# A change to a kernel

A Trainium2 kernel in raw Bass. Each change is traced through the code before it is run; then its result is given, and at the end why.

## The inputs

From the reference program:

~~~python
kernel_name = 'mk_gps_d1_gnn_r8_30fe5f'
~~~

The reference program's inputs, by name, type and shape:

~~~text
x: float32 [12500, 256]
src: int32 [212500]
dst: int32 [212500]
edge_weight: float32 [212500]
L0_gnn_weight_l: float32 [256, 256]
L0_gnn_bias_l: float32 [256]
L0_gnn_weight_r: float32 [256, 256]
L0_gnn_bias_r: float32 [256]
L0_mix_Wqkv: float32 [256, 768]
L0_mix_Wproj: float32 [256, 256]
L0_mix_bproj: float32 [256]
L0_mix_ln_g: float32 [256]
L0_mix_ln_b: float32 [256]
L0_mix_Wg1: float32 [256, 64]
L0_mix_bg1: float32 [64]
L0_mix_Wg2: float32 [64, 256]
L0_mix_bg2: float32 [256]
L0_ffn_gamma: float32 [256]
L0_ffn_beta: float32 [256]
L0_ffn_Wr: float32 [256, 8]
L0_ffn_br: float32 [8]
L0_ffn_W1: float32 [8, 256, 512]
L0_ffn_b1: float32 [8, 512]
L0_ffn_W2: float32 [8, 512, 256]
L0_ffn_b2: float32 [8, 256]
~~~

## The kernel

This version passes the check below. Parts that the changes do not touch are left out, as marked.

~~~python
from contextlib import ExitStack
import numpy as np
# ... lines 3 to 8 stand in the diff
ACT = mybir.ActivationFunctionType
AX_X = mybir.AxisListType.X
P = 128
N, D = 12500, 256
E = 212500
NH, HD = 8, 32
GH = 64
NE, HID = 8, 512
EPS = 1e-5
TILES = -(-N // P)
LAST = N - (TILES - 1) * P
PAIRS = TILES // 2
NPAD = TILES * P
# ... lines 22 to 27 stand in the diff
ETILES = CHUNKS // P
EFULL = E // P
NACC = 4
TRASH = NPAD
AGG_ROWS = NPAD + P
assert TILES % 2 == 0 and CHUNKS % P == 0 and CHUNK_GROUP % NACC == 0
CAP = 2 * P
BLOCKS = -(-NPAD // CAP) + NE - 1
BLOCKS += BLOCKS % 2
REGION = NPAD + CAP
# ... lines 38 to 40 left out
def build(nc, t, scratch, out):
    with ExitStack() as ctx:
        def sb(name, shape, dt=F32):
            return ctx.enter_context(nc.sbuf_tensor(name, shape, dt))
        def sem(name):
            return ctx.enter_context(nc.semaphore(name))
        ident = sb("ident", [P, P])
        prior = sb("prior", [P, P])
        trash = sb("trash", [P, 1])
        iota8 = sb("iota8", [P, NE])
        lower = sb("lower", [P, P])
        iotaq = sb("iotaq", [P, BLOCKS])
        nodes = sb("nodes", [P, TILES])
        base = sb("base", [P, 2 * NE])
        run = sb("run", [P, 2 * NE])
        offset = sb("offset", [1, 2, BLOCKS], I32)[:].rearrange("p m q -> p (m q)")
        expert = sb("expert", [1, 2, BLOCKS], I32)[:].rearrange("p m q -> p (m q)")
        ones = sb("ones", [P, P])
# ... lines 59 to 86 stand in the diff
        s_pool = sem("setup_pool")
        s_flt = sem("setup_flt")
        s_turn = sem("setup_turn")
        s_taken = sem("setup_taken")
        s_zeroed = sem("setup_zeroed")
        s_tail = sem("setup_tail")
        dram = {"src": t["src"], "dst": t["dst"], "wt": t["edge_weight"]}
        block = ctx.enter_context(nc.Block())
# ... lines 95 to 103 stand in the diff
                sp.dma_start(raw[k][0:rest_rows, full_tiles, :],
# ... lines 105 to 116 stand in the diff
            nc.vector.memset(raw["src"][:, full_tiles, :], 0).then_inc(s_clear, 1)
# ... lines 118 to 135 stand in the diff
            nc.gpsimd.iota(prior[:], pattern=[[0, P]], base=TRASH, channel_multiplier=1,
                           allow_small_or_imprecise_dtypes=True).then_inc(s_pool, 1)
            nc.gpsimd.iota(trash[:], pattern=[[0, 1]], base=TRASH, channel_multiplier=1,
                           allow_small_or_imprecise_dtypes=True)
            nc.gpsimd.affine_select(out=lower[:], in_=ones[:], compare_op=ALU.is_ge, fill=0.0, base=-1,
                                    pattern=[[1, P]], channel_multiplier=-1)
            nc.gpsimd.iota(iotaq[:], pattern=[[1, BLOCKS]], base=0, channel_multiplier=0,
                           allow_small_or_imprecise_dtypes=True)
            nc.gpsimd.iota(nodes[:], pattern=[[P, TILES]], base=0, channel_multiplier=1,
                           allow_small_or_imprecise_dtypes=True)
            for a in (base, run):
                nc.gpsimd.iota(a[:], pattern=[[0, 2], [REGION, NE]], base=0, channel_multiplier=0,
# ... lines 148 to 163 stand in the diff
                    n += 1
def first(i):
    return isinstance(i, int) and i == 0
def norm_phase(nc, t, scratch, psum, ident, gscale, kmax, wk):
    with ExitStack() as ctx:
        def sb(name, shape, dt=F32):
            return ctx.enter_context(nc.sbuf_tensor(name, shape, dt))
        def sem(name):
            return ctx.enter_context(nc.semaphore(name))
# ... lines 173 to 201 left out
        T = [psum[0], psum[1]]
        H = [psum[2], psum[3]]
# ... lines 204 to 330 left out
        def _(act):
            def unload(i, s):
# ... lines 333 to 338 left out
                nc.scalar.copy(xnT[:, s, :, :].rearrange("p a c -> p (a c)"), T[s][:, 0:D]).then_inc(s_xT, 1)
            def emit(i, s):
# ... lines 341 to 344 left out
                nc.scalar.copy(hrow[:, s, :], H[s][:, 0:D]).then_inc(s_h, 1)
# ... lines 346 to 355 left out
            with act.Fori(1, PAIRS) as i:
# ... lines 357 to 359 left out
                unload(i, 1)
                emit(i, 0)
# ... lines 362 to 392 stand in the diff
        wproj = sb("wproj", [P, HALF, D])
        wr = sb("wr", [P, HALF, D])
# ... lines 395 to 440 left out
        s_p = sem("m_projected")
        s_x1 = sem("m_x1")
# ... lines 443 to 448 stand in the diff
            return a.rearrange("(a p) -> p a", p=P)
        def row(a):
            return a.rearrange("(a n) -> a n", a=1)
        def pair_rows(a, i):
            return a[bass.ds(i * 2 * P, 2 * P), :].rearrange("(a p) d -> p a d", p=P)
# ... lines 454 to 460 left out
        WEIGHTS = 16 * len(weights)
        @block.sync
# ... lines 463 to 468 stand in the diff
                    sp.wait_ge(s_gt, n - 1)
                at = bass.ds(i * 2 * P + s * P, P)
                sp.dma_start(xr[:, s, :], scratch["xn"][at, :]).then_inc(s_x2[s], 16)
                sp.dma_start(xT[:, s, :, :].rearrange("p a c -> p (a c)"), scratch["xnT"][at, :]).then_inc(s_x2[s], 16)
            def load_pair(i, last=False):
                sp.dma_start(xT[:].rearrange("p s a c -> p s (a c)"), pair_rows(scratch["xnT"], i)).then_inc(s_x3, 16)
                if last:
                    sp.dma_start(xr[:, 0, :], t["x"][(TILES - 2) * P:(TILES - 1) * P, :]).then_inc(s_x3, 16)
                    sp.dma_start(xr[0:LAST, 1, :], t["x"][(TILES - 1) * P:N, :]).then_inc(s_x3, 16)
                else:
                    sp.dma_start(xr[:], pair_rows(t["x"], i)).then_inc(s_x3, 16)
# ... lines 480 to 524 stand in the diff
            group(GROUPS - 1, last=True)
            for r in range(NACC):
# ... lines 527 to 534 stand in the diff
                                    ALU.max).then_inc(s_prep, 1)
            dve.wait_ge(s_w, WEIGHTS)
            for a in range(HALF):
                nc.vector.tensor_scalar(wg1s[:, a, :], wg1[:, a, :], lng[:, a:a + 1], None, ALU.mult)
                nc.vector.tensor_scalar(lnb_all[:, a, :], ones[:], lnb[:, a:a + 1], None, ALU.mult)
            nc.vector.tensor_scalar(bg2h[:], bg2[:], 0.5, None, ALU.mult)
            nc.vector.tensor_tensor(bsum[:], brows[:, 0, :], brows[:, 1, :], ALU.add).then_inc(s_prep, 1)
            dve.wait_ge(s_prep, 3)
            nc.vector.tensor_tensor(bsum[:], bsum[:], brows[:, 2, :], ALU.add).then_inc(s_prep, 1)
            dve.wait_ge(s_pprep, 2)
            nc.vector.tensor_scalar(nmax[:], psum[5][0:1, 0:D], -1.0, None, ALU.mult).then_inc(s_prep, 1)
# ... lines 546 to 571 stand in the diff
                    dve.wait_ge(s_ge, i)
                for s in range(2):
                    last = nc.vector.scalar_tensor_tensor(out=hp[:, s, :], in0=psum[4][:, s * GH:(s + 1) * GH],
                                                          scalar=gscale[:, bass.ds(2 * i + s, 1)], in1=hbias[:],
                                                          op0=ALU.mult, op1=ALU.add)
                last.then_inc(s_hp, 1)
            def gate_apply(i):
                dve.wait_ge(s_th, i + 1)
                dve.wait_ge(s_op, i + 1)
                if not first(i):
                    dve.wait_ge(s_p, i)
                nc.vector.scalar_tensor_tensor(out=oT[:].rearrange("p a c -> p (a c)"),
                                               in0=tg[:].rearrange("p a c -> p (a c)"), scalar=1.0,
                                               in1=psum[6][:, :], op0=ALU.add, op1=ALU.mult).then_inc(s_o, 1)
            def residual(i, last=False):
                dve.wait_ge(s_p, i + 1)
                dve.wait_ge(s_x3, 32 * (i + 1) + 16 * last)
                if not first(i):
                    dve.wait_ge(s_x1st, 16 * i)
# ... lines 591 to 603 stand in the diff
            dve.wait_ge(s_gt, TILES)
            nc.vector.tensor_copy(GTs[:].rearrange("p a n -> p (a n)"), psum[5][:, :]).then_inc(s_cv, 1)
# ... lines 606 to 626 left out
        def _(pe):
# ... lines 628 to 638 left out
            nc.tensor.matmul(psum[6][:, 0:GH], ones[0:1, :], bg1[:], start=False, stop=True)
            for a in range(HALF):
                for b in range(HALF):
                    last = nc.tensor.transpose(psum[7][:, a * D + b * P:a * D + (b + 1) * P],
# ... lines 643 to 663 stand in the diff
                if not (first(i) and s == 0):
                    pe.wait_ge(s_ek, n)
                for a in range(HALF):
                    nc.tensor.matmul(psum[4][:, 0:D], xT[:, s, a, :], wk[:, a, :], start=(a == 0), stop=False)
                nc.tensor.matmul(psum[4][:, 0:D], ones[0:1, :], nmax[:], start=False, stop=True).then_inc(s_k, 1)
# ... lines 669 to 679 left out
            def gate_hidden(i, last):
                pe.wait_ge(s_x3, 32 * (i + 1) + 16 * last)
                if not first(i):
                    pe.wait_ge(s_hgt, i)
                for s in range(2):
                    for a in range(HALF):
                        mm = nc.tensor.matmul(psum[4][:, s * GH:(s + 1) * GH], xT[:, s, a, :], wg1s[:, a, :],
                                              start=(a == 0), stop=(a == HALF - 1))
                mm.then_inc(s_hg, 1)
            def gate_turn(i):
                pe.wait_ge(s_ge, i + 1)
                pe.nop(nofuse=True)
                for s in range(2):
                    mm = nc.tensor.transpose(psum[4][0:GH, (s + 1) * P:(s + 2) * P], hg[:, s, :], ident[:])
                mm.then_inc(s_ht, 1)
            def gate_out(i):
# ... lines 696 to 701 left out
                mm.then_inc(s_gp, 1)
# ... lines 703 to 708 left out
                mm.then_inc(s_op, 1)
            def project(i):
# ... lines 711 to 713 left out
                for s in range(2):
# ... lines 715 to 717 left out
                    for a in range(HALF):
# ... lines 719 to 739 stand in the diff
            group(LASTP, context_steps(LASTP, last=True))
            pe.wait_ge(s_cv, 2)
            for a in range(HALF):
                for b in range(HALF):
                    mm = nc.tensor.matmul(psum[4][:, a * D:(a + 1) * D], GTs[:, b, a * P:(a + 1) * P], wv[:, b, :],
                                          start=(b == 0), stop=(b == HALF - 1))
            mm.then_inc(s_ctx, 1)
            pe.wait_ge(s_cv, 3)
            for a in range(HALF):
                for b in range(HALF):
                    mm = nc.tensor.matmul(psum[7][:, a * D:(a + 1) * D], wqT[:, b, a * P:(a + 1) * P], cm[:, b, :],
                                          start=(b == 0), stop=(b == HALF - 1))
            mm.then_inc(s_ctx, 1)
            pe.wait_ge(s_cv, 4)
            group(PAIRS, mix_steps(0))
# ... lines 755 to 770 stand in the diff
                if not first(i):
                    act.wait_ge(s_gt, n - 1)
                nc.scalar.activation(ek[:, s, :], psum[4][:, 0:D], ACT.Exp).then_inc(s_ek, 1)
            def gelu(i):
                act.wait_ge(s_hp, i + 1)
                if not first(i):
                    act.wait_ge(s_ht, i)
                nc.scalar.activation(hg[:], hp[:], ACT.Gelu).then_inc(s_ge, 1)
            def gelu_out(i):
                act.wait_ge(s_ht, i + 1)
                if not first(i):
                    act.wait_ge(s_gp, i)
                nc.scalar.copy(hgT[:].rearrange("p s c -> p (s c)"), psum[4][0:GH, P:3 * P]).then_inc(s_hgt, 1)
            def tanh(i):
                act.wait_ge(s_gp, i + 1)
                if not first(i):
                    act.wait_ge(s_o, i)
                for a in range(HALF):
                    last = nc.scalar.activation(tg[:, a, :], psum[5][:, a * D:(a + 1) * D], ACT.Tanh,
# ... lines 790 to 802 stand in the diff
            with act.Fori(1, PAIRS) as g:
                group(g, exp_steps(g))
            group(PAIRS, mix_steps(0))
            with act.Fori(1, PAIRS) as i:
# ... lines 807 to 812 stand in the diff
    body(1, 0)
    body(1, 1)
    with engine.Fori(2, PAIRS // 2) as k:
# ... lines 816 to 823 left out
def route_phase(nc, t, scratch, psum, ident, ones, zeros, iota8, lower, run, nodes):
    with ExitStack() as ctx:
        def sb(name, shape, dt=F32):
            return ctx.enter_context(nc.sbuf_tensor(name, shape, dt))
        def sem(name):
            return ctx.enter_context(nc.semaphore(name))
# ... lines 830 to 857 left out
        s_sum = sem("r_sum")
# ... lines 859 to 872 left out
        T = [psum[0], psum[1]]
# ... lines 874 to 1087 left out
        def sb(name, shape, dt=F32):
            return ctx.enter_context(nc.sbuf_tensor(name, shape, dt))
        def sem(name):
            return ctx.enter_context(nc.semaphore(name))
# ... lines 1092 to 1109 left out
            def step(ins):
                done[0] += 1
                ins.then_inc(s_v, 1)
                dve.wait_ge(s_v, done[0])
# ... lines 1114 to 1154 left out
def expert_phase(nc, t, scratch, out, psum, ident, offset, expert):
    with ExitStack() as ctx:
        def sb(name, shape, dt=F32):
            return ctx.enter_context(nc.sbuf_tensor(name, shape, dt))
        def sem(name):
            return ctx.enter_context(nc.semaphore(name))
# ... lines 1161 to 1173 left out
        H = [psum[r] for r in range(HC)]
        Y = [psum[HC], psum[HC + 1]]
        T = [psum[6], psum[7]]
# ... lines 1177 to 1188 left out
        s_add = sem("x_added")
# ... lines 1190 to 1297 left out
        def _(dve):
            def body(k, s, m):
                q = 2 * k + s
                dve.wait_ge(s_th, q + 1)
                if not first(k):
                    dve.wait_ge(s_add, 32 * (q - 1))
                nc.vector.tensor_copy(node[:, s], zin[:, s, :, D])
                nc.vector.tensor_scalar(share[:, s], th[:, s], 0.5, 0.5, ALU.mult, ALU.add).then_inc(s_share, 1)
# ... lines 1306 to 1312 left out
                for c in range(2):
                    nc.vector.tensor_scalar(y[:, s, c, :], y[:, s, c, :], share[:, s, c:c + 1], None,
                                            ALU.mult).then_inc(s_y, 1)
            over_blocks(dve, body)
        @block.gpsimd
        def _(pool):
            def body(k, s, m):
                q = 2 * k + s
                for c in range(2):
                    pool.wait_ge(s_y, 2 * q + c + 1)
                    if not (first(k) and s == 0 and c == 0):
                        pool.wait_ge(s_add, 16 * (2 * q + c))
                    pool.nop(nofuse=True)
                    pool.indirect_dma_start(scratch["x1"][:, :],
                                            bass.IndirectOffsetOnAxis(ap=node[:, s, c:c + 1], axis=0),
                                            y[:, s, c, :], None, compute_op=ALU.add).then_inc(s_add, 16)
# ... lines 1329 to 1333 left out
def kernel(**inputs):
# ... lines 1335 to 1339 left out
    arrays, t = {}, {}
    for name in _INS:
# ... lines 1342 to 1351 stand in the diff
    out = nc.dram_tensor("out_0_dram", (N, D), _mybir.dt.float32, kind="ExternalOutput").ap()
    build(nc, t, scratch, out)
    r = _run(nc, [arrays], core_ids=[0])
    return r.results[0]["out_0_dram"]
~~~

## The check

Each version is built for the chip and then run in the instruction-level simulator with its race detector on. The run must end, and the outputs must be finite and agree with the reference within bounds. A version can fail by a data race, a semaphore race, a deadlock, NaN or inf, wrong values, a read of memory that it has not written, or a refusal by the build. The simulator fills memory that was never written with NaN and refuses most reads of bytes that still belong to an earlier tile.

## Change 1, to the kernel above

~~~diff
--- before.py
+++ after.py
@@ -3,6 +3,7 @@
 import concourse.bass as bass
 from concourse import mybir
 F32 = mybir.dt.float32
+BF16 = mybir.dt.bfloat16
 I32 = mybir.dt.int32
 U32 = mybir.dt.uint32
 ALU = mybir.AluOpType
@@ -22,6 +23,8 @@
 HALF = D // P
 HC = HID // P
 CHUNK_GROUP = 16
+WINDOW = 8
+BATCH = 4
 EROWS = -(-E // P)
 GROUPS = -(-EROWS // CHUNK_GROUP)
 CHUNKS = GROUPS * CHUNK_GROUP
@@ -59,28 +62,59 @@
         zeros = sb("zeros", [P, 512])
         gscale = sb("gscale", [P, TILES])
         srcf = sb("srcf", [P, CHUNKS])
+        srchi = sb("srchi", [P, CHUNKS], BF16)
+        srclo = sb("srclo", [P, CHUNKS], BF16)
+        identb = sb("identb", [P, P], BF16)
+        iotaf = sb("iotaf", [P, P])
         wtf = sb("wtf", [P, CHUNKS])
         dsti = sb("dsti", [P, CHUNKS], I32)
+        locf = sb("locf", [P, CHUNKS])
+        base_row = sb("window_base", [1, CHUNKS // WINDOW], I32)
+        general = sb("general_group", [1, GROUPS], I32)
         psum = [ctx.enter_context(nc.psum_tensor(f"bank{i}", [P, 512], F32)) for i in range(8)]
-        setup_phase(nc, ctx, t, scratch, psum, ident, prior, trash, iota8, ones, zeros, srcf, wtf, dsti,
-                    lower, iotaq, nodes, base, run)
+        edges = dict(src=srcf, hi=srchi, lo=srclo, identb=identb, iota=iotaf, weight=wtf, dst=dsti, local=locf,
+                     base=base_row, general=general)
+        setup_phase(nc, ctx, t, scratch, psum, ident, prior, trash, iota8, ones, zeros,
+                    lower, iotaq, nodes, base, run, edges)
         with ExitStack() as mid:
             kmax = mid.enter_context(nc.sbuf_tensor("kmax", [P, D], F32))
             wk = mid.enter_context(nc.sbuf_tensor("wk", [P, HALF, D], F32))
             norm_phase(nc, t, scratch, psum, ident, gscale, kmax, wk)
             edge_mix_phase(nc, t, scratch, psum, ident, prior, trash, ones, zeros, gscale,
-                           srcf, wtf, dsti, kmax, wk)
+                           edges, kmax, wk)
         route_phase(nc, t, scratch, psum, ident, ones, zeros, iota8, lower, run, nodes)
         plan_phase(nc, scratch, iotaq, base, run, offset, expert, trash)
         expert_phase(nc, t, scratch, out, psum, ident, offset, expert)
-def setup_phase(nc, outer, t, scratch, psum, ident, prior, trash, iota8, ones, zeros, srcf, wtf, dsti,
-                lower, iotaq, nodes, base, run):
+def setup_phase(nc, outer, t, scratch, psum, ident, prior, trash, iota8, ones, zeros,
+                lower, iotaq, nodes, base, run, edges):
     with ExitStack() as ctx:
         def sem(name):
             return ctx.enter_context(nc.semaphore(name))
         raw = {k: ctx.enter_context(nc.sbuf_tensor(f"raw_{k}", [P, ETILES, P], dt))
                for k, dt in (("src", I32), ("dst", I32), ("wt", F32))}
-        flt = {k: ctx.enter_context(nc.sbuf_tensor(f"flt_{k}", [P, ETILES, P], F32)) for k in ("src", "dst")}
+        flt = {k: ctx.enter_context(nc.sbuf_tensor(f"flt_{k}", [P, ETILES, P], F32)) for k in ("src", "dst", "loc")}
+        srcf, wtf, dsti, locf = edges["src"], edges["weight"], edges["dst"], edges["local"]
+        def sb(name, shape, dt=F32):
+            return ctx.enter_context(nc.sbuf_tensor(name, shape, dt))
+        raw_end = sb("raw_end", [P, P], I32)
+        flt_end = sb("flt_end", [P, P])
+        low = sb("low", [P, P])
+        high = sb("high", [P, P])
+        wbase = sb("wbase", [P, P // WINDOW])
+        whigh = sb("whigh", [P, P // WINDOW])
+        wfit = sb("wfit", [P, P // WINDOW])
+        gfit = sb("gfit", [P, P // CHUNK_GROUP])
+        wbase_i = sb("wbase_i", [P, P // WINDOW], I32)
+        ggen = sb("ggen", [P, P // CHUNK_GROUP], I32)
+        cbase = sb("cbase", [P, P])
+        cfit = sb("cfit", [P, P])
+        tbase = sb("tbase", [P, P])
+        tfit = sb("tfit", [P, P])
+        tgen = sb("tgen", [P, P])
+        srcint = sb("srcint", [P, CHUNKS], I32)
+        s_win = sem("setup_windows")
+        s_wturn = sem("setup_windows_turned")
+        s_plan = sem("setup_plan_moved")
         s_clear = sem("setup_clear")
         s_load = sem("setup_load")
         s_const = sem("setup_const")
@@ -95,9 +129,10 @@
         full_tiles = EFULL // P
         rest_rows = EFULL - full_tiles * P
         rest = E - EFULL * P
+        WSPAN, WPLAN, WLOCAL = 3, 13, 18
         @block.sync
         def _(sp):
-            sp.wait_ge(s_clear, 4)
+            sp.wait_ge(s_clear, 5)
             for k, a in dram.items():
                 sp.dma_start(raw[k][:, 0:full_tiles, :],
                              a[0:full_tiles * P * P].rearrange("(t c p) -> c t p", c=P, p=P)).then_inc(s_load, 16)
@@ -105,12 +140,23 @@
                              a[full_tiles * P * P:EFULL * P].rearrange("(c p) -> c p", p=P)).then_inc(s_load, 16)
                 sp.dma_start(raw[k][rest_rows:rest_rows + 1, full_tiles, 0:rest],
                              a[EFULL * P:E].rearrange("(a p) -> a p", a=1)).then_inc(s_load, 16)
+            sp.dma_start(raw_end[0:rest_rows, :],
+                         t["dst"][full_tiles * P * P:EFULL * P].rearrange("(c p) -> c p", p=P)).then_inc(s_load, 16)
+            sp.dma_start(raw_end[rest_rows:rest_rows + 1, 0:rest],
+                         t["dst"][EFULL * P:E].rearrange("(a p) -> a p", a=1)).then_inc(s_load, 16)
             for acc in scratch["agg"]:
                 v = acc.rearrange("(a p) d -> p a d", p=P)
                 rows = AGG_ROWS // P
                 for a in range(0, rows, 2):
                     n = min(2, rows - a)
                     sp.dma_start(v[:, a:a + n, :], zeros[:, 0:n * D].rearrange("p (a d) -> p a d", a=n)).then_inc(s_zeroed, 16)
+            sp.wait_ge(s_win, WPLAN)
+            sp.dma_start(scratch["base"].rearrange("(t w) -> t w", t=ETILES), wbase_i[0:ETILES, :]).then_inc(s_plan, 16)
+            sp.dma_start(scratch["general"].rearrange("(t w) -> t w", t=ETILES), ggen[0:ETILES, :]).then_inc(s_plan, 16)
+            sp.wait_ge(s_plan, 32)
+            sp.dma_start(edges["base"][:], scratch["base"].rearrange("(a w) -> a w", a=1)).then_inc(s_plan, 16)
+            sp.dma_start(edges["general"][:], scratch["general"].rearrange("(a w) -> a w", a=1)).then_inc(s_plan, 16)
+            sp.wait_ge(s_plan, 64)
             sp.wait_ge(s_zeroed, 16 * NACC * (-(-(AGG_ROWS // P) // 2)))
         @block.vector
         def _(dve):
@@ -118,18 +164,68 @@
             nc.vector.memset(raw["dst"][:, full_tiles, :], 0).then_inc(s_clear, 1)
             nc.vector.memset(raw["wt"][:, full_tiles, :], 0.0).then_inc(s_clear, 1)
             nc.vector.memset(zeros[:], 0.0).then_inc(s_clear, 1)
+            nc.vector.memset(raw_end[:], NPAD).then_inc(s_clear, 1)
             nc.vector.memset(ones[:], 1.0).then_inc(s_const, 1)
-            dve.wait_ge(s_load, 16 * 9)
+            nc.vector.memset(low[:], 0.0)
+            nc.vector.memset(high[:], 0.0)
+            dve.wait_ge(s_load, 16 * 11)
             nc.vector.tensor_copy(flt["src"][:], raw["src"][:]).then_inc(s_flt, 1)
             nc.vector.tensor_copy(flt["dst"][:], raw["dst"][:]).then_inc(s_flt, 1)
+            nc.vector.tensor_copy(flt_end[:], raw_end[:]).then_inc(s_flt, 1)
+            done = [0]
+            def step(*ins):
+                for i in ins:
+                    i.then_inc(s_win, 1)
+                done[0] += len(ins)
+                dve.wait_ge(s_win, done[0])
+            dve.wait_ge(s_flt, 3)
+            step(nc.vector.tensor_reduce(low[:, 0:full_tiles], flt["dst"][:, 0:full_tiles, :], AX_X, ALU.min),
+                 nc.vector.tensor_reduce(low[:, full_tiles:ETILES], flt_end[:].rearrange("p (a c) -> p a c", a=1), AX_X, ALU.min),
+                 nc.vector.tensor_reduce(high[:, 0:ETILES], flt["dst"][:], AX_X, ALU.max))
+            assert done[0] == WSPAN
+            dve.wait_ge(s_wturn, 2)
+            step(nc.vector.tensor_reduce(wbase[:], psum[4][:, 0:P].rearrange("p (w c) -> p w c", c=WINDOW), AX_X, ALU.min),
+                 nc.vector.tensor_reduce(whigh[:], psum[5][:, 0:P].rearrange("p (w c) -> p w c", c=WINDOW), AX_X, ALU.max))
+            step(nc.vector.tensor_scalar(wbase[:], wbase[:], float(NPAD - P), None, ALU.min))
+            step(nc.vector.tensor_tensor(whigh[:], whigh[:], wbase[:], ALU.subtract),
+                 nc.vector.tensor_copy(wbase_i[:], wbase[:]))
+            step(nc.vector.tensor_scalar(wfit[:], whigh[:], float(P), None, ALU.is_lt))
+            step(nc.vector.tensor_reduce(gfit[:], wfit[:].rearrange("p (g h) -> p g h", h=CHUNK_GROUP // WINDOW), AX_X, ALU.min))
+            step(nc.vector.tensor_scalar(ggen[:], gfit[:], -1.0, 1.0, ALU.mult, ALU.add),
+                 nc.vector.tensor_copy(cbase[:].rearrange("p (w c) -> p w c", c=WINDOW),
+                                       wbase[:].rearrange("p (w a) -> p w a", a=1).to_broadcast([P, P // WINDOW, WINDOW])),
+                 nc.vector.tensor_copy(cfit[:].rearrange("p (g c) -> p g c", c=CHUNK_GROUP),
+                                       gfit[:].rearrange("p (g a) -> p g a", a=1).to_broadcast([P, P // CHUNK_GROUP, CHUNK_GROUP])))
+            assert done[0] == WPLAN
+            dve.wait_ge(s_wturn, 4)
+            step(nc.vector.tensor_copy(tbase[:], psum[4][:, P:2 * P]),
+                 nc.vector.tensor_copy(tfit[:], psum[5][:, P:2 * P]))
+            step(nc.vector.tensor_scalar(tgen[:], tfit[:], -1.0, 1.0, ALU.mult, ALU.add))
+            for i in range(ETILES):
+                last = nc.vector.tensor_scalar(flt["loc"][:, i, :], flt["dst"][:, i, :], tbase[:, i:i + 1], tfit[:, i:i + 1],
+                                               ALU.subtract, ALU.mult)
+            step(last)
+            dve.wait_ge(s_pool, 3)
+            for i in range(ETILES):
+                last = nc.vector.scalar_tensor_tensor(out=flt["loc"][:, i, :], in0=edges["iota"][:], scalar=tgen[:, i:i + 1],
+                                                      in1=flt["loc"][:, i, :], op0=ALU.mult, op1=ALU.add)
+            step(last)
+            assert done[0] == WLOCAL
             n = 0
             for i in range(ETILES):
-                for dst in (srcf, dsti, wtf):
+                for dst in (srcf, dsti, wtf, locf):
                     dve.wait_ge(s_turn, n + 1)
                     nc.vector.tensor_copy(dst[:, i * P:(i + 1) * P], psum[n % 4][:, 0:P]).then_inc(s_taken, 1)
                     n += 1
+            dve.wait_ge(s_taken, n)
+            step(nc.vector.tensor_copy(srcint[:], srcf[:]), nc.vector.tensor_copy(edges["identb"][:], ident[:]))
+            step(nc.vector.tensor_scalar(srcint[:], srcint[:], P - 1, None, ALU.bitwise_and))
+            step(nc.vector.tensor_copy(edges["lo"][:], srcint[:]))
+            step(nc.vector.tensor_tensor(edges["hi"][:], srcf[:], edges["lo"][:], ALU.subtract))
         @block.gpsimd
         def _(pool):
+            nc.gpsimd.iota(edges["iota"][:], pattern=[[1, P]], base=0, channel_multiplier=0,
+                           allow_small_or_imprecise_dtypes=True).then_inc(s_pool, 1)
             pool.wait_ge(s_const, 1)
             nc.gpsimd.affine_select(out=ident[:], in_=ones[:], compare_op=ALU.is_equal, fill=0.0, base=0,
                                     pattern=[[-1, P]], channel_multiplier=1).then_inc(s_const, 1)
@@ -148,16 +244,23 @@
                                allow_small_or_imprecise_dtypes=True)
             nc.gpsimd.iota(iota8[:], pattern=[[1, NE]], base=0, channel_multiplier=0,
                            allow_small_or_imprecise_dtypes=True)
-            pool.wait_ge(s_pool, 1)
+            pool.wait_ge(s_pool, 2)
             nc.gpsimd.affine_select(out=prior[:], in_=prior[:], compare_op=ALU.is_ge, fill=0.0, base=-1,
                                     pattern=[[-1, P]], channel_multiplier=1).then_inc(s_pool, 1)
         @block.tensor
         def _(pe):
             pe.wait_ge(s_const, 2)
             pe.wait_ge(s_flt, 2)
+            pe.wait_ge(s_win, WSPAN)
+            nc.tensor.transpose(psum[4][:, 0:P], low[:], ident[:]).then_inc(s_wturn, 1)
+            nc.tensor.transpose(psum[5][:, 0:P], high[:], ident[:]).then_inc(s_wturn, 1)
+            pe.wait_ge(s_win, WPLAN)
+            nc.tensor.transpose(psum[4][:, P:2 * P], cbase[:], ident[:]).then_inc(s_wturn, 1)
+            nc.tensor.transpose(psum[5][:, P:2 * P], cfit[:], ident[:]).then_inc(s_wturn, 1)
+            pe.wait_ge(s_win, WLOCAL)
             n = 0
             for i in range(ETILES):
-                for a in (flt["src"], flt["dst"], raw["wt"]):
+                for a in (flt["src"], flt["dst"], raw["wt"], flt["loc"]):
                     if n >= 4:
                         pe.wait_ge(s_taken, n - 3)
                     nc.tensor.transpose(psum[n % 4][:, 0:P], a[:, i, :], ident[:]).then_inc(s_turn, 1)
@@ -362,31 +465,37 @@
                 emit(i, 1)
             act.wait_ge(s_fin, 3)
             nc.scalar.activation(gstd[:], gvar[:], ACT.Sqrt).then_inc(s_gstd, 1)
-def edge_mix_phase(nc, t, scratch, psum, ident, prior, trash, ones, zeros, gscale, srcf, wtf, dsti, kmax, wk):
+def edge_mix_phase(nc, t, scratch, psum, ident, prior, trash, ones, zeros, gscale, edges, kmax, wk):
     with ExitStack() as ctx:
         def sb(name, shape, dt=F32):
             return ctx.enter_context(nc.sbuf_tensor(name, shape, dt))
         def sem(name):
             return ctx.enter_context(nc.semaphore(name))
-        scol = sb("scol", [P, CHUNK_GROUP])
+        srcf, wtf, dsti, locf = edges["src"], edges["weight"], edges["dst"], edges["local"]
         gidx = sb("gidx", [P, CHUNK_GROUP], I32)
         sidx = sb("sidx", [P, CHUNK_GROUP], I32)
         rows = sb("rows", [P, CHUNK_GROUP, D])
-        Emat = sb("Emat", [P, 2, P])
-        seen = sb("seen", [P, 2, P])
-        seen_sum = sb("seen_sum", [P, 2])
-        msg = sb("msg", [P, NACC, D])
-        B = [psum[0], psum[1]]
+        pick = sb("pick", [P, 2, BATCH, P])
+        Emat = sb("Emat", [P, 2, BATCH, P])
+        seen = sb("seen", [P, BATCH, P])
+        seen_sum = sb("seen_sum", [P, CHUNK_GROUP])
+        Cmat = sb("Cmat", [P, 2, BATCH, P])
+        msg = sb("msg", [P, 2 * BATCH, D])
+        B, C = psum[0], psum[1]
         M = [psum[2], psum[3]]
         s_gidx = sem("e_gather_rows_known")
-        s_scol = sem("e_targets_staged")
-        s_rows = [sem(f"e_rows_gathered{j}") for j in range(CHUNK_GROUP)]
+        s_rows = [sem(f"e_rows_at_hand{h}") for h in range(2)]
+        HALF_ROWS = 16 * WINDOW
         s_B = sem("e_targets_spread")
-        s_E = sem("e_matrix")
+        s_E = sem("e_matrices")
         s_sidx = sem("e_add_rows_known")
+        s_C = sem("e_combined")
+        s_Cc = sem("e_combined_out")
         s_sum = sem("e_sums")
         s_msg = sem("e_message")
         s_add = [sem(f"e_added{r}") for r in range(NACC)]
+        NB = CHUNK_GROUP // BATCH
+        assert NB == 4 and BATCH == NACC and CHUNK_GROUP == 2 * WINDOW
         wq = sb("wq", [P, HALF, D])
         wqT = sb("wqT", [P, HALF, D])
         wv = sb("wv", [P, HALF, D])
@@ -443,6 +552,10 @@
         s_x1st = sem("m_x1_stored")
         block = ctx.enter_context(nc.Block())
         LASTP = PAIRS - 1
+        def take_steps(steps, *places):
+            for at, what in steps:
+                if at in places:
+                    what()
         def halves(a):
             return a.rearrange("(a p) n -> p a n", p=P)
         def column(a):
@@ -463,6 +576,15 @@
         def _(sp):
             for dst, src in weights:
                 sp.dma_start(dst, src, allow_slow_non_contiguous=True).then_inc(s_w, 16)
+            def load_window(g, h):
+                if not first(g):
+                    sp.wait_ge(s_sum, 2 * NB * (g - 1) + NB * (h + 1))
+                    sp.nop(nofuse=True)
+                gen = sp.value_load(edges["general"][0:1, bass.ds(g, 1)], min_val=0, max_val=1)
+                with sp.If(gen == 0):
+                    at = sp.value_load(edges["base"][0:1, bass.ds(2 * g + h, 1)], min_val=0, max_val=NPAD - P)
+                    sp.dma_start(rows[:, WINDOW * h, :], scratch["h"][bass.ds(at, P), :]).then_inc(s_rows[h], 16)
+                    sp.nop(nofuse=True).then_inc(s_rows[h], HALF_ROWS - 16)
             def load_tile(i, s):
                 n = 2 * i + s
                 if not first(i):
@@ -480,45 +602,61 @@
             def store_pair(i):
                 sp.wait_ge(s_x1, i + 1)
                 sp.dma_start(pair_rows(scratch["x1"], i), x1[:]).then_inc(s_x1st, 16)
+            load_window(0, 0)
+            load_window(0, 1)
             load_tile(0, 0)
             load_tile(0, 1)
+            load_window(1, 0)
             with sp.Fori(1, PAIRS) as i:
                 load_tile(i, 0)
+                load_window(i, 1)
                 load_tile(i, 1)
+                load_window(i + 1, 0)
             sp.wait_ge(s_gt, TILES)
             load_pair(0)
+            def mix_turn(i, last=False):
+                load_window(PAIRS + i, 1)
+                load_window(PAIRS + 1 + i, 0)
+                store_pair(i)
+                load_pair(i + 1, last)
             with sp.Fori(0, LASTP - 1) as i:
-                store_pair(i)
-                load_pair(i + 1)
-            store_pair(LASTP - 1)
-            load_pair(LASTP, last=True)
+                mix_turn(i)
+            mix_turn(LASTP - 1, last=True)
+            load_window(PAIRS + LASTP, 1)
+            load_window(2 * PAIRS, 0)
             store_pair(LASTP)
+            load_window(2 * PAIRS, 1)
+            with sp.Fori(2 * PAIRS + 1, GROUPS) as g:
+                load_window(g, 0)
+                load_window(g, 1)
             sp.wait_ge(s_x1st, 16 * PAIRS)
         @block.gpsimd
         def _(pool):
-            def gather(j):
-                pool.indirect_dma_start(rows[:, j, :], None, scratch["h"][:, :],
-                                        bass.IndirectOffsetOnAxis(ap=gidx[:, j:j + 1], axis=0)).then_inc(s_rows[j], 16)
+            def gather(g, h):
+                gen = pool.value_load(edges["general"][0:1, bass.ds(g, 1)], min_val=0, max_val=1)
+                with pool.If(gen == 1):
+                    pool.wait_ge(s_gidx, 2 * g + h + 1)
+                    pool.nop(nofuse=True)
+                    for j in range(WINDOW * h, WINDOW * (h + 1)):
+                        pool.indirect_dma_start(rows[:, j, :], None, scratch["h"][:, :],
+                                                bass.IndirectOffsetOnAxis(ap=gidx[:, j:j + 1], axis=0)).then_inc(s_rows[h], 16)
             def group(g, last=False):
                 for j in range(CHUNK_GROUP):
-                    n = CHUNK_GROUP * g + j
-                    r = j % NACC
-                    uses = (CHUNK_GROUP // NACC) * g + j // NACC
-                    pool.wait_ge(s_sidx, n + 1)
-                    pool.wait_ge(s_msg, n + 1)
-                    if not (first(g) and j < NACC):
-                        pool.wait_ge(s_add[r], 16 * uses)
+                    b, r = j // BATCH, j % BATCH
+                    if r == 0:
+                        pool.wait_ge(s_sidx, NB * g + b + 1)
+                    if r % 2 == 0:
+                        pool.wait_ge(s_msg, 2 * (NB * g + b) + r // 2 + 1)
+                    if not (first(g) and b == 0):
+                        pool.wait_ge(s_add[r], 16 * (NB * g + b))
                     pool.nop(nofuse=True)
                     pool.indirect_dma_start(scratch["agg"][r][:, :],
                                             bass.IndirectOffsetOnAxis(ap=sidx[:, j:j + 1], axis=0),
-                                            msg[:, r, :], None, compute_op=ALU.add).then_inc(s_add[r], 16)
-                    if not last:
-                        pool.wait_ge(s_gidx, n + CHUNK_GROUP + 1)
-                        pool.nop(nofuse=True)
-                        gather(j)
-            pool.wait_ge(s_gidx, CHUNK_GROUP)
-            for j in range(CHUNK_GROUP):
-                gather(j)
+                                            msg[:, j % (2 * BATCH), :], None, compute_op=ALU.add).then_inc(s_add[r], 16)
+                    if not last and (j + 1) % WINDOW == 0:
+                        gather(g + 1, j // WINDOW)
+            gather(0, 0)
+            gather(0, 1)
             group(0)
             with pool.Fori(1, GROUPS - 1) as g:
                 group(g)
@@ -527,8 +665,7 @@
                 pool.wait_ge(s_add[r], 16 * CHUNKS // NACC)
         @block.vector
         def _(dve):
-            nc.vector.tensor_copy(gidx[:], dsti[:, 0:CHUNK_GROUP]).then_inc(s_gidx, CHUNK_GROUP)
-            nc.vector.tensor_copy(scol[:], srcf[:, 0:CHUNK_GROUP]).then_inc(s_scol, CHUNK_GROUP)
+            nc.vector.tensor_copy(gidx[:], dsti[:, 0:CHUNK_GROUP]).then_inc(s_gidx, 2)
             nc.vector.memset(cm[:], 0.0).then_inc(s_prep, 1)
             dve.wait_ge(s_pprep, 1)
             nc.vector.tensor_reduce(kcol[:], psum[4][:, 0:D].rearrange("p (a c) -> p a c", a=HALF), AX_X,
@@ -546,26 +683,40 @@
             dve.wait_ge(s_pprep, 3)
             nc.vector.tensor_copy(hbias[:], psum[6][:, 0:GH]).then_inc(s_prep, 1)
             nc.vector.tensor_copy(wqT[:].rearrange("p a n -> p (a n)"), psum[7][:, :]).then_inc(s_prep, 1)
-            def edge(g, j, last):
-                n = CHUNK_GROUP * g + j
-                s = j % 2
-                dve.wait_ge(s_B, n + 1)
-                if not (first(g) and j < 2):
-                    dve.wait_ge(s_sum, n - 1)
-                nc.vector.tensor_scalar(Emat[:, s, :], B[s][:, 0:P], srcf[:, bass.ds(n, 1)], wtf[:, bass.ds(n, 1)],
-                                        ALU.is_equal, ALU.mult)
-                nc.vector.scalar_tensor_tensor(out=seen[:, s, :], in0=B[s][:, 0:P], scalar=srcf[:, bass.ds(n, 1)],
-                                               in1=prior[:], op0=ALU.is_equal, op1=ALU.mult,
-                                               accum_out=seen_sum[:, s:s + 1]).then_inc(s_E, 1)
-                dve.wait_ge(s_E, n + 1)
+            def picks(g, b):
+                nb = NB * g + b
+                if not (first(g) and b < 2):
+                    dve.wait_ge(s_C, nb - 1)
+                for q in range(BATCH):
+                    nc.vector.tensor_scalar(pick[:, b % 2, q, :], edges["iota"][:], locf[:, bass.ds(BATCH * nb + q, 1)],
+                                            None, ALU.is_equal)
+            def matrices(g, b):
+                nb = NB * g + b
+                dve.wait_ge(s_B, nb + 1)
+                for q in range(BATCH):
+                    n = bass.ds(BATCH * nb + q, 1)
+                    nc.vector.tensor_scalar(Emat[:, b % 2, q, :], B[:, q * P:(q + 1) * P], srcf[:, n], wtf[:, n],
+                                            ALU.is_equal, ALU.mult)
+                for q in range(BATCH):
+                    last = nc.vector.scalar_tensor_tensor(out=seen[:, q, :], in0=B[:, q * P:(q + 1) * P],
+                                                          scalar=srcf[:, bass.ds(BATCH * nb + q, 1)],
+                                                          in1=prior[:], op0=ALU.is_equal, op1=ALU.mult,
+                                                          accum_out=seen_sum[:, BATCH * b + q:BATCH * b + q + 1])
+                last.then_inc(s_E, 1)
+            def add_rows(g, b, last):
+                nb = NB * g + b
+                dve.wait_ge(s_E, nb + 1)
                 if not first(g):
-                    dve.wait_ge(s_add[j % NACC], 16 * ((CHUNK_GROUP // NACC) * (g - 1) + j // NACC + 1))
-                nc.vector.tensor_scalar(sidx[:, j:j + 1], seen_sum[:, s:s + 1], trash[:, 0:1],
-                                        srcf[:, bass.ds(n, 1)], ALU.min, ALU.max).then_inc(s_sidx, 1)
-                if not last:
-                    nc.vector.tensor_copy(scol[:, j:j + 1], srcf[:, bass.ds(n + CHUNK_GROUP, 1)]).then_inc(s_scol, 1)
-                    dve.wait_ge(s_rows[j], 16 * (g + 1))
-                    nc.vector.tensor_copy(gidx[:, j:j + 1], dsti[:, bass.ds(n + CHUNK_GROUP, 1)]).then_inc(s_gidx, 1)
+                    dve.wait_ge(s_msg, 2 * nb - 2)
+                cols = slice(BATCH * b, BATCH * (b + 1))
+                nc.vector.scalar_tensor_tensor(out=sidx[:, cols], in0=seen_sum[:, cols], scalar=trash[:, 0:1],
+                                               in1=srcf[:, bass.ds(BATCH * nb, BATCH)],
+                                               op0=ALU.min, op1=ALU.max).then_inc(s_sidx, 1)
+                if b % 2 == 1 and not last:
+                    h = b // 2
+                    dve.wait_ge(s_rows[h], HALF_ROWS * (g + 1))
+                    nc.vector.tensor_copy(gidx[:, WINDOW * h:WINDOW * (h + 1)],
+                                          dsti[:, bass.ds(CHUNK_GROUP * (g + 1) + WINDOW * h, WINDOW)]).then_inc(s_gidx, 1)
             def gate_scale(i):
                 dve.wait_ge(s_hg, i + 1)
                 if not first(i):
@@ -591,13 +742,14 @@
                 nc.vector.tensor_tensor(x1[:].rearrange("p a d -> p (a d)"), xr[:].rearrange("p a d -> p (a d)"),
                                         psum[7][:, :], ALU.add).then_inc(s_x1, 1)
             def group(g, steps, last=False):
-                for j in range(CHUNK_GROUP):
-                    edge(g, j, last)
-                    for at, what in steps:
-                        if at == j:
-                            what()
+                for b in range(NB):
+                    picks(g, b)
+                    take_steps(steps, 4 * b)
+                    matrices(g, b)
+                    add_rows(g, b, last)
+                    take_steps(steps, 4 * b + 1, 4 * b + 2, 4 * b + 3)
             def mix_steps(i, last=False):
-                return [(1, lambda: gate_scale(i)), (9, lambda: gate_apply(i)), (13, lambda: residual(i, last))]
+                return [(5, lambda: gate_scale(i)), (12, lambda: gate_apply(i)), (15, lambda: residual(i, last))]
             group(0, [])
             with dve.Fori(1, PAIRS) as g:
                 group(g, [])
@@ -643,21 +795,38 @@
                                                wq[:, b, a * P:(a + 1) * P], ident[:])
             last.then_inc(s_pprep, 1)
             pe.wait_ge(s_prep, 7)
-            def spread(g, j):
-                n = CHUNK_GROUP * g + j
-                pe.wait_ge(s_scol, n + 1)
-                if not (first(g) and j < 2):
-                    pe.wait_ge(s_E, n - 1)
-                nc.tensor.matmul(B[j % 2][:, 0:P], scol[:, j:j + 1].to_broadcast([P, P]), ident[:],
-                                 start=True, stop=True).then_inc(s_B, 1)
-            def message(g, j):
-                n = CHUNK_GROUP * g + j
-                pe.wait_ge(s_rows[j], 16 * (g + 1))
-                pe.wait_ge(s_E, n + 1)
-                if not (first(g) and j < 2):
-                    pe.wait_ge(s_msg, n - 1)
-                nc.tensor.matmul(M[j % 2][:, 0:D], Emat[:, j % 2, :], rows[:, j, :],
-                                 start=True, stop=True).then_inc(s_sum, 1)
+            def spread(g, b):
+                nb = NB * g + b
+                if not (first(g) and b == 0):
+                    pe.wait_ge(s_E, nb)
+                for q in range(BATCH):
+                    for part in (edges["hi"], edges["lo"]):
+                        mm = nc.tensor.matmul(B[:, q * P:(q + 1) * P],
+                                              part[:, bass.ds(BATCH * nb + q, 1)].to_broadcast([P, P]), edges["identb"][:],
+                                              start=part is edges["hi"], stop=part is edges["lo"])
+                mm.then_inc(s_B, 1)
+            def combine(g, b):
+                nb = NB * g + b
+                pe.wait_ge(s_E, nb + 1)
+                if not (first(g) and b == 0):
+                    pe.wait_ge(s_Cc, nb)
+                for q in range(BATCH):
+                    mm = nc.tensor.matmul(C[:, q * P:(q + 1) * P], pick[:, b % 2, q, :], Emat[:, b % 2, q, :],
+                                          start=True, stop=True)
+                mm.then_inc(s_C, 1)
+            def message(g, b, p, gen):
+                nb = NB * g + b
+                h = b // 2
+                if p == 0:
+                    pe.wait_ge(s_rows[h], HALF_ROWS * (g + 1))
+                    pe.wait_ge(s_Cc, nb + 1)
+                if not (first(g) and b == 0):
+                    pe.wait_ge(s_msg, 2 * nb - 1 + p)
+                for q in (2 * p, 2 * p + 1):
+                    slot = WINDOW * h + gen * (BATCH * b + q - WINDOW * h)
+                    mm = nc.tensor.matmul(M[p][:, (q % 2) * D:(q % 2 + 1) * D], Cmat[:, b % 2, q, :],
+                                          rows[:, bass.ds(slot, 1), :], start=True, stop=True)
+                mm.then_inc(s_sum, 1)
             def keys(i, s):
                 n = 2 * i + s
                 pe.wait_ge(s_x2[s], 32 * (i + 1))
@@ -719,21 +888,29 @@
                         nc.tensor.matmul(bank, xT[:, s, a, :], wr[:, a, :], start=False, stop=False)
                     mm = nc.tensor.matmul(bank, ones[0:1, :], bsum[:], start=False, stop=True)
                 mm.then_inc(s_p, 1)
-            def group(g, steps):
-                for j in range(CHUNK_GROUP):
-                    spread(g, j)
-                    if j >= 1:
-                        message(g, j - 1)
-                    for at, what in steps:
-                        if at == j:
-                            what()
-                message(g, CHUNK_GROUP - 1)
+            def gathered(g):
+                return pe.value_load(edges["general"][0:1, bass.ds(g, 1)], min_val=0, max_val=1)
+            def group(g, steps, last=False):
+                gen = gathered(g)
+                for b in range(NB):
+                    if b < NB - 1:
+                        spread(g, b + 1)
+                    elif not last:
+                        spread(g + 1, 0)
+                    combine(g, b)
+                    take_steps(steps, 4 * b)
+                    back = (g, b - 1, gen) if b else None if first(g) else (g - 1, NB - 1, gathered(g - 1))
+                    for p in range(2):
+                        if back:
+                            message(back[0], back[1], p, back[2])
+                        take_steps(steps, *((4 * b + 1, 4 * b + 2) if p == 0 else (4 * b + 3,)))
             def context_steps(i, last=False):
                 return [(0, lambda: keys(i, 0)), (4, lambda: context(i, 0)), (5, lambda: keys(i, 1)),
                         (9, lambda: context(i, 1, LAST if last else P))]
             def mix_steps(i, last=False):
-                return [(0, lambda: gate_hidden(i, last)), (4, lambda: gate_turn(i)), (8, lambda: gate_out(i)),
+                return [(3, lambda: gate_hidden(i, last)), (8, lambda: gate_turn(i)), (10, lambda: gate_out(i)),
                         (12, lambda: project(i))]
+            spread(0, 0)
             group(0, context_steps(0))
             with pe.Fori(1, LASTP) as g:
                 group(g, context_steps(g))
@@ -755,16 +932,27 @@
             with pe.Fori(1, LASTP) as i:
                 group(PAIRS + i, mix_steps(i))
             group(PAIRS + LASTP, mix_steps(LASTP, last=True))
-            with pe.Fori(2 * PAIRS, GROUPS) as g:
+            with pe.Fori(2 * PAIRS, GROUPS - 1) as g:
                 group(g, [])
+            group(GROUPS - 1, [], last=True)
+            for p in range(2):
+                message(GROUPS - 1, NB - 1, p, gathered(GROUPS - 1))
         @block.scalar
         def _(act):
-            def take(g, j):
-                n = CHUNK_GROUP * g + j
-                act.wait_ge(s_sum, n + 1)
-                if not (first(g) and j < NACC):
-                    act.wait_ge(s_add[j % NACC], 16 * ((CHUNK_GROUP // NACC) * g + j // NACC))
-                nc.scalar.copy(msg[:, j % NACC, :], M[j % 2][:, 0:D]).then_inc(s_msg, 1)
+            def combined(g, b):
+                nb = NB * g + b
+                act.wait_ge(s_C, nb + 1)
+                if not (first(g) and b < 2):
+                    act.wait_ge(s_sum, 2 * nb - 2)
+                nc.scalar.copy(Cmat[:, b % 2].rearrange("p q c -> p (q c)"), C[:, :]).then_inc(s_Cc, 1)
+            def take(g, b, p):
+                nb = NB * g + b
+                act.wait_ge(s_sum, 2 * nb + p + 1)
+                if not (first(g) and b < 2):
+                    for r in (2 * p, 2 * p + 1):
+                        act.wait_ge(s_add[r], 16 * (nb - 1))
+                at = BATCH * (b % 2) + 2 * p
+                nc.scalar.copy(msg[:, at:at + 2, :].rearrange("p q c -> p (q c)"), M[p][:, :]).then_inc(s_msg, 1)
             def exponential(i, s):
                 n = 2 * i + s
                 act.wait_ge(s_k, n + 1)
@@ -790,13 +978,16 @@
                                                 bias=bg2h[:, a:a + 1], scale=0.5)
                 last.then_inc(s_th, 1)
             def group(g, steps):
-                for j in range(CHUNK_GROUP):
-                    take(g, j)
-                    for at, what in steps:
-                        if at == j:
-                            what()
+                for b in range(NB):
+                    combined(g, b)
+                    take_steps(steps, 4 * b)
+                    back = (g, b - 1) if b else None if first(g) else (g - 1, NB - 1)
+                    for p in range(2):
+                        if back:
+                            take(back[0], back[1], p)
+                        take_steps(steps, *((4 * b + 1, 4 * b + 2) if p == 0 else (4 * b + 3,)))
             def mix_steps(i):
-                return [(2, lambda: gelu(i)), (5, lambda: gelu_out(i)), (9, lambda: tanh(i))]
+                return [(7, lambda: gelu(i)), (9, lambda: gelu_out(i)), (11, lambda: tanh(i))]
             def exp_steps(i):
                 return [(2, lambda: exponential(i, 0)), (7, lambda: exponential(i, 1))]
             group(0, exp_steps(0))
@@ -807,6 +998,8 @@
                 group(PAIRS + i, mix_steps(i))
             with act.Fori(2 * PAIRS, GROUPS) as g:
                 group(g, [])
+            for p in range(2):
+                take(GROUPS - 1, NB - 1, p)
 def over_pairs(engine, body):
     body(0, 0)
     body(0, 1)
@@ -1342,10 +1535,12 @@
         a = _np.ascontiguousarray(inputs[name])
         arrays[f"in_{name}_dram"] = a
         t[name] = nc.dram_tensor(f"in_{name}_dram", a.shape, _mybir.dt.from_np(a.dtype), kind="ExternalInput").ap()
-    def internal(name, shape):
-        return nc.dram_tensor(name, shape, _mybir.dt.float32, kind="Internal").ap()
+    def internal(name, shape, dtype=_mybir.dt.float32):
+        return nc.dram_tensor(name, shape, dtype, kind="Internal").ap()
     scratch = {"xn": internal("xn_rows", (NPAD, D)), "xnT": internal("xn_turned", (NPAD, D)),
                "h": internal("h_rows", (NPAD, D)), "x1": internal("x1_rows", (AGG_ROWS, D)),
+               "base": internal("window_bases", (CHUNKS // WINDOW,), _mybir.dt.int32),
+               "general": internal("general_groups", (GROUPS,), _mybir.dt.int32),
                "b1": internal("b1_turned", (NE, P, HC)),
                "table": [internal(f"table{m}", (NE * REGION + CAP, ROW)) for m in range(2)],
                "agg": [internal(f"agg{r}", (AGG_ROWS, D)) for r in range(NACC)]}
~~~

### Trace

**Step 1. The hunks, in order.**
- Constants: BF16, `WINDOW = 8`, `BATCH = 4`.
- `build`: `srchi`, `srclo`, `identb`, `iotaf`, `locf`, `base_row`, `general`, passed as `edges`.
- `setup_phase`: 14 working tiles, `raw_end`/`flt_end`, `s_win`, `s_wturn`, `s_plan`, banks 4 and 5, four transposes per tile, and `s_pool` shifted by one.
- `edge_mix_phase` buffers: `pick`, `Emat`, `Cmat` in two slots of four, `msg` in eight, single banks `B` and `C`, two `s_rows`.
- SP `load_window`; Pool conditional `gather` and batched scatter; DVE `picks`/`matrices`/`add_rows`; PE `spread`/`combine`/`message`; ACT `combined`/`take`; moved step numbers; final drains; two DRAM scratches.

**Step 2. Sizes.** EROWS = 1661, GROUPS = 104, CHUNKS = 1664, ETILES = 13, full_tiles = 12, rest_rows = 124, rest = 20. `base` holds 13·16 = 208 = CHUNKS/8, and `general` holds 13·8 = 104. Persistent growth is about 15 KiB per partition and the edge phase adds about 12 KiB. The other phases' tiles are left out, so no total can be formed.

**Step 3. Setup counts.** The `s_win` steps add 3 (WSPAN), then 2, 1, 2, 1, 1, 3 = 13 (WPLAN), then 2, 1, 1, 1 = 18 (WLOCAL). Loads: 9 + 2 = 11, matching `16 * 11`. `s_clear`: four old memsets plus `raw_end` = 5. Pool: `iotaf` makes `s_pool` 1, `prior` 2, the select 3; the waits ask 2 and 3. All agree.

**Step 4. Setup dependencies.** Is `low` safe between memset and reduce? `dve.wait_ge(s_flt, 3)` waits for later copies on the same FIFO engine. The Trainium skill's VectorE page says a same-engine read after write needs a semaphore; each dependent stage here goes through `step`, which waits on its own increment. PE's second pair of transposes into banks 4 and 5 waits WPLAN, after both DVE reductions of those banks, so no bank is shared in time. `identb` copies `ident` after `s_wturn`, and PE had waited `s_const` 2. SP waits 32 on `s_plan` before re-reading the DRAM scratch, then 64 for everything.

**Step 5. Window values.** Padding is NPAD in `raw_end` for the minimum and 0 in `raw["dst"]` for the maximum, so a partly real last window is right. The base is clamped to NPAD − P = 12416, so `at + 128` ≤ 12544. In a fitting group, padded edges get a negative (or unselected) local value or weight 0. In a general group, `loc = 0 + iota * 1`, which is p after the transpose, so `pick` is the identity. `Cmat = pickᵀ·Emat`, and `Cmatᵀ·rows` is the wanted sum. A late window reads h rows 12500 to 12543, whose writer is left out; the last xn tile is also read whole by `load_tile`, which points to finite pads but does not prove it.

**Step 6. bf16 spread.** `lo` = src & 127 and `hi` is a multiple of 128 up to 97·128: seven significant bits each, exact. Within each q, hi starts and lo stops before the next q starts. The PSUM page says `first_mm` clears bits for the whole bank, not data, so the finished columns survive. Four columns of 128 fill `B` exactly; `M[p]` takes two of 256.

**Step 7. Slot reuse.** With nb = 4g + b:
- `B`: PE waits `s_E` ≥ nb, so matrices nb−1 have finished reading.
- `pick`, `Emat`: DVE waits `s_C` ≥ nb−1, so combine nb−2 is done.
- `C`: PE waits `s_Cc` ≥ nb. `Cmat`: ACT waits `s_sum` ≥ 2nb−2, so messages through nb−2 are done.
- `M[p]`: the wait is `s_msg` ≥ 2nb−1+p, exactly the take of (nb−1, p).
- `msg`: slot 4(b%2)+r; ACT waits `s_add[r]` ≥ 16(nb−1), so scatter nb−2 has landed.

**Step 8. `sidx` has lost its direct `s_add` wait.** Column set b is reused from nb−4. DVE waits `s_msg` ≥ 2nb−2, which implies take(nb−2, 0) and take(nb−2, 1). Those waited `s_add[0..3]` ≥ 16(nb−3), so scatter nb−4 is complete on every r. For g = 1, b = 0: `s_msg` ≥ 6, take 2 waited 16. Covered.

**Step 9. `rows` and its semaphore.** A window gives 16 + 112 = 128; eight gathers give 8·16 = 128. Could group g+1's increments meet a wait meant for g? `load_window(g+1,h)` waits `s_sum` ≥ 8g+4(h+1), and those messages waited `s_rows[h]` ≥ 128(g+1). The early nop alone gives only 112. Pool's gather waits `s_gidx` 2(g+1)+h+1; DVE's running count is 2+2g+(h+1), the same number, signalled after the `s_rows` wait. It also sits after the `s_msg` wait of batch 2h+1. `slot` is 8h when gen = 0 and 4b+q when gen = 1, matching who wrote it.

**Step 10. Deadlock, context part.** SP at i: tile(i,0), window(i,1) needing `s_sum` ≥ 8i, tile(i,1), window(i+1,0) needing 8i+4. PE at b = 0 does keys(i,0) and then messages of group i−1 batch 3, giving 8i; keys(i,1) comes at b = 1; messages of batch 1 come at b = 2. Each SP wait precedes nothing its producer needs. Entering the loop, window(1,0) needs 4, reached in group 0 at b = 2.

**Step 11. Deadlock, mix part.** gate_hidden is at PE b=0 end; gate_scale at DVE b=1; gelu at ACT b=1 end; gate_turn at PE b=2; gelu_out after ACT take(1,0); gate_out between PE messages of batch 1; tanh at ACT b=2 end; gate_apply before DVE matrices 3. Does PE's `spread(g+1, 0)` at b=3 block it? It needs matrices 3, hence tanh and `s_op`; gate_out was issued at b=2 (`s_op`'s body is partly left out). Project at b=3 then feeds residual 15. SP stores after `s_x1` and loads the next pair, wanted only at the next gate_hidden. Windows run (97,1), (98,0), (98,1), then 99 to 103 without gaps.

**Step 12. Ends.** PE drains messages of batch 3 of group 103, ACT takes them, and Pool's final wait is 16·416 per accumulator. `last` skips spread(104) and the gidx column past 1663.

**Step 13. Legality.** The `rhs` is [P, 1, D] at a register offset, 256 free elements, matching the output. Pointer scalars are all fp32. The int mask is raw-bit mode on int32. Register use by the added `value_load` calls cannot be counted from the printed lines; the Trainium skill does not say.

**Step 14. Weighing.** No fault has been found. The riskiest new access is the rewriting of `sidx` under `s_msg` alone, closed by ACT's `act.wait_ge(s_add[r], 16 * (nb - 1))`. The remaining doubts are unseen register limits and pad rows of h. The forecast is a pass.

Verdict before the run: it passes the check (chance of passing: 70 in 100).

### Result

The version passed the check.

## Why change 1 passed

A near version deadlocked:

~~~text
DeadlockException: Deadlock detected!
simulate(): machine quiescent with 6 timeline(s) still parked — deadlock:
  Core 0: PE waits for SP, SP waits for PE.
  The program has branches, so an instruction said to be still to come may never run.
  Core 0: PE is stuck at I-3664 (RegisterAlu, just before kernel.py:837): m_tile_loaded0 (Sem149) is 32 and must be >= 64. SP I-1149 (DMACopy, kernel.py:593) would add 16, but comes 16 instructions after I-1104, where SP is stuck; 1 more instruction would add to it.
[cut]
~~~

From that version to this one:

~~~diff
--- before.py
+++ after.py
@@ -608,24 +608,23 @@
             load_tile(0, 1)
             load_window(1, 0)
-            load_window(1, 1)
             with sp.Fori(1, PAIRS) as i:
                 load_tile(i, 0)
+                load_window(i, 1)
+                load_tile(i, 1)
                 load_window(i + 1, 0)
-                load_tile(i, 1)
-                load_window(i + 1, 1)
             sp.wait_ge(s_gt, TILES)
             load_pair(0)
+            def mix_turn(i, last=False):
+                load_window(PAIRS + i, 1)
+                load_window(PAIRS + 1 + i, 0)
+                store_pair(i)
+                load_pair(i + 1, last)
             with sp.Fori(0, LASTP - 1) as i:
-                load_window(PAIRS + 1 + i, 0)
-                load_window(PAIRS + 1 + i, 1)
-                store_pair(i)
-                load_pair(i + 1)
-            load_window(PAIRS + LASTP, 0)
+                mix_turn(i)
+            mix_turn(LASTP - 1, last=True)
             load_window(PAIRS + LASTP, 1)
-            store_pair(LASTP - 1)
-            load_pair(LASTP, last=True)
             load_window(2 * PAIRS, 0)
+            store_pair(LASTP)
             load_window(2 * PAIRS, 1)
-            store_pair(LASTP)
             with sp.Fori(2 * PAIRS + 1, GROUPS) as g:
                 load_window(g, 0)
~~~

The easiest place to break is SP's single in-order stream, which carries both tile loads and window loads. `load_window(g, h)` waits for `s_sum` ≥ 8(g−1) + 4(h+1), so `load_window(1, 1)` needs 8. Group 0 issues only the messages of batches 0 to 2, which bring `s_sum` to 6. The last two come in group 1 at b = 0, after `take_steps(steps, 4 * b)` has run `keys(1, 0)`. That step waits for `s_x2[0]` ≥ 64, and `load_tile(1, 0)` supplies the increments.

The near version put `load_window(1, 1)` before the loop, ahead of that tile. Its message shows PE with `m_tile_loaded0` at 32, needing 64, and the SP copy that would add 16 coming after the instruction where SP is stuck. SP's own wait is cut, so `s_sum` at 6 of 8 is the likely pair.

This version issues `load_tile(i, 0)` and then `load_window(i, 1)`. PE passes keys and the batch 3 messages reach 8i. `load_tile(i, 1)` now also precedes `load_window(i + 1, 0)`, which needs 8i + 4 from messages at b = 2, after `keys(i, 1)` at b = 1. The near version's order there would close a second cycle (not run by itself).

The rule comes from the code: a queue must not wait on work that needs its own later instructions.

On a chip. No chip run of this version is shown, and a pass in the simulator leaves that open.

The trace in hindsight. The forecast was right. Step 10 decided it: it placed each window wait (8i, then 8i+4) against `keys(i, 0)` and `keys(i, 1)` in PE order, which is the order the near version broke.

Step 2 is false in "the edge phase adds about 12 KiB". New `pick`, `Emat`, `seen`, `seen_sum`, `Cmat` and `msg` total 22592 bytes. They replace 6216 bytes (with `scol`), so growth is 16376 bytes, about 16 KiB.

Steps 5, 11 and 13 rested partly on left-out lines: the writer of h's pad rows, the `s_op` part of `gate_out`, and register use. The pass settles these doubts for the build and the simulator, along with the space total.

To carry over. When loads with different waits share one in-order queue, check for each wait whether its producer must first pass a step that needs a load issued later on that queue, and do it for the first loop trip with the real counts.
